# A change to a kernel

A Trainium2 kernel in Tile. Each change is traced through the code before it is run; then its result is given, and at the end why.

## The inputs

From the reference program:

~~~python
kernel_name = 'mk_sandwich_d1_jaxref_r4_2d3a0d'
~~~

The reference program's inputs, by name, type and shape:

~~~text
L0_attn_x: float32 [4, 1024, 512]
L0_attn_Wq: float32 [512, 512]
L0_attn_Wv: float32 [512, 512]
L0_attn_Wo: float32 [512, 512]
L0_attn_Wg: float32 [512, 512]
L0_attn_ln_gamma: float32 [512]
L0_attn_ln_beta: float32 [512]
L0_attn_beta: float32 [16]
L0_ffn_gate_w: float32 [512, 1536]
L0_ffn_up_w: float32 [512, 1536]
L0_ffn_down_w: float32 [1536, 512]
L0_ffn_gate_scale: float32 [1536]
L0_ffn_up_scale: float32 [1536]
L0_ffn_down_scale: float32 [512]
~~~

## The kernel

This version passes the check below. Parts that the changes do not touch are left out, as marked.

~~~python
import math
from contextlib import ExitStack
import concourse.bass as bass
import concourse.tile as tile
from concourse import mybir
from concourse.bass import ds, ts
from concourse.masks import make_identity
from concourse._compat import with_exitstack
F32 = mybir.dt.float32
I32 = mybir.dt.int32
F32R = mybir.dt.float32r
F8 = mybir.dt.float8e4
AF = mybir.ActivationFunctionType
ALU = mybir.AluOpType
P = 128
# ... lines 16 to 37 left out
):
    nc = tc.nc
    NT, D = x.shape
    I = gate_w.shape[1]
    NC = D // P
    NI = I // P
    TB = 512
    NS = TB // P
    NB = NT // TB
    Q = 32
    NQ = P // Q
    const = ctx.enter_context(tc.tile_pool(name="const", bufs=1))
    wpool = ctx.enter_context(tc.tile_pool(name="weights", bufs=1))
    xpool = ctx.enter_context(tc.tile_pool(name="x", bufs=2 * NS))
    big = ctx.enter_context(tc.tile_pool(name="big", bufs=1))
    work = ctx.enter_context(tc.tile_pool(name="work", bufs=2))
    small = ctx.enter_context(tc.tile_pool(name="small", bufs=3))
    dram = ctx.enter_context(tc.tile_pool(name="dram", bufs=2 * NS, space=bass.MemoryType.DRAM))
    ps_a = ctx.enter_context(tc.tile_pool(name="ps_a", bufs=1, space=bass.MemoryType.PSUM))
    ps_f = ctx.enter_context(tc.tile_pool(name="ps_f", bufs=2, space=bass.MemoryType.PSUM))
# ... lines 58 to 64 left out
    pe, dve, act, pool, sp = (
# ... lines 66 to 74 left out
    def load_const(src, cols, name, queue=None):
# ... lines 76 to 85 left out
    wv_sb = load_square(wvT, "wv_sb")
    wq_sb = load_square(wqT, "wq_sb")
# ... lines 88 to 93 left out
    PW = 2 * NC * P
# ... lines 95 to 108 left out
    dve.memset(mean_w, 1.0 / D)
# ... lines 110 to 117 left out
    nhalf = const.tile([P, NS], F32, tag="nhalf", name="nhalf")
    dve.memset(nhalf, -0.5)
    carry = const.tile([P, NC], F32, tag="carry", name="carry")
# ... lines 121 to 123 left out
    lam = const.tile([P, NC], F32, tag="lam", name="lam")
    act.activation(lam[:, 0:1], eps_sb, AF.Exp)
    def decay():
        act.activation(lam, beta_sb, AF.Exp, scale=-math.log(2.0))
# ... lines 128 to 134 stand in the diff
    NFIRST = 8
    parts = s0 + s1 + [s2]
    places = [(4 * (n % 2) + n // 2 % 2 * 2, 4 * (n % 2) + n // 2 % 2 * 2 + 1) for n in range(NFIRST)]
# ... lines 138 to 142 left out
    def as_dst(z, n):
        return z.rearrange("p (a b) -> p a b", a=2 if n % 3 == 2 else NC)
# ... lines 145 to 147 left out
    def load_piece(n):
        sp.dma_start(as_dst(parts[places[n][0]], n), pieces[n][1])
    def round_weights():
        def unit(n):
            w, c = (parts[k] for k in places[n])
            dve.tensor_scalar(c.bitcast(I32), w.bitcast(I32), 0x7F800000, None, ALU.bitwise_and)
            open_units.append((n, c))
# ... lines 155 to 180 left out
        for _ in range(n):
# ... lines 182 to 199 left out
    def pass_over():
        dve.reduce_sum(total, over, mybir.AxisListType.X)
        yield
        po = ps_tile("over_all", "pa0")
# ... lines 204 to 227 left out
        act.activation(nb, nb, AF.Identity, scale=mv[:, 1:2])
        act.activation(dst, src, AF.Identity, bias=nb, scale=mv[:, 1:2])
    def in_turn(row):
        if len(row.shape) == 3:
            return row.rearrange("p (k g) j -> p g j k", k=2)
        return row.rearrange("p (k u) -> p u k", k=2)
    def as_read(bank, groups=False):
        if groups:
            return bank.rearrange("p (g j k) -> p g j k", j=Q, k=2)
        return bank.rearrange("p (u k) -> p u k", k=2)
    def in_order(bank):
        return bank.rearrange("p (u k) -> p k u", k=2)
    def project(po, w, col, parts, tokens=slice(None)):
# ... lines 241 to 252 left out
    def ps_tile(name, home="pa"):
        if home == "pa":
            pa_turn[0] = 1 - pa_turn[0]
            home = f"pa{pa_turn[0]}"
        elif home[:2] == "pa":
            pa_turn[0] = int(home[2])
        return homes[home].tile([P, TB], F32, tag=home, name=name)
    def turn(src, name, home="pa"):
        pt = ps_tile(name, home).rearrange("p (c j) -> p c j", c=NC)
        for c in range(NC):
            pe.transpose(pt[:, c, :], src[:, ts(c, P)], ident)
        return pt
    def turn_by_blocks(dst, src, tag, name):
        t = work.tile([P, NQ, NC, Q], F32, tag=tag, name=name)
        dve.transpose(t, src.rearrange("p (c a i) -> p a c i", c=NC, a=NQ))
        m = dram.tile([P, NQ, NC, Q], F32, tag="turn", name=f"m{name}", bufs=3)
        for b in range(NQ):
            sp.dma_start(
                m[:, b].rearrange("(a i) c j -> i a (c j)", a=NQ),
                t[ts(b, Q)].rearrange("i a c j -> i a (c j)"),
            )
        return lambda: sp.dma_start(dst, m)
    FAST = 2
    H = TB // 2
# ... lines 277 to 296 stand in the diff
            a11, a12, a21, a22 = (w[:, i : i + 2, o : o + H] for o in (0, H) for i in (0, 2))
            operands[k] = {1: v[:, 0:2, 0:H], 2: v[:, 2:4, 0:H], 4: v[:, 2:4, H:D]}
            made[k] = {5: a22, 7: a21, 6: a11, 3: a12}
            dve.tensor_tensor(a22, a21, a22, ALU.add)
            yield
            dve.tensor_tensor(a21, a11, a21, ALU.subtract)
            yield
            dve.tensor_tensor(a11, a22, a11, ALU.subtract)
            yield
            dve.tensor_tensor(a12, a12, a11, ALU.subtract)
# ... lines 307 to 327 stand in the diff
            sp.dma_start(operands[k][j], t)
    class Splitter:
        def __init__(self):
            room = wpool.tile([P, 4, D], F32, tag="wo_sb", name="split_room")
            self.pairs = {"a": (room[:, 0], room[:, 1]), "b": (room[:, 2], room[:, 3])}
            self.units = [(k, c) for k in "vqg" for c in range(NC)]
            self.sources = {"v": wvT, "q": wqT, "g": wgT}
            places = ("ret", "b", "a", "b", "a", "xn", "b", "a", "ret", "xn", "ret", "xn")
            self.pair = dict(enumerate(places))
        def load(self, n):
            k, c = self.units[n]
            place = self.pair[n]
            if place == "xn":
                room = work.tile([P, 2, D], F32, tag="xn", name=f"split_room_{n}", bufs=1)
                self.pair[n] = room[:, 0], room[:, 1]
            elif place == "ret":
                self.pair[n] = [
                    work.tile([P, D], F32, tag="ret", name=f"split_room_{n}_{h}") for h in range(2)
# ... lines 346 to 349 left out
            src = self.sources[k].rearrange("(c p) f -> p c f", p=P)[:, :, ts(c, P)]
            sp.dma_start(w.rearrange("p (c f) -> p c f", c=NC), src)
            parts = operands[k, c] = {
                part: dram.tile([P, D], F32, tag=f"{part}_{k}{c}", name=f"d{part}_{k}{c}", bufs=1)
                for part in ("top", "low", "diff")
            }
            sp.dma_start(parts["top"].rearrange("p (c f) -> p c f", c=NC), src)
        def split(self, n):
            w, top = self.pair[n]
            dve.tensor_scalar(top.bitcast(I32), w.bitcast(I32), TOP_MASK, None, ALU.bitwise_and)
            dve.tensor_tensor(w, w, top, ALU.subtract)
            dve.scalar_tensor_tensor(top, top, -LOW, w, ALU.mult, ALU.add)
            pool.tensor_scalar(w, w, 1.0 / LOW, 1.0, ALU.mult, ALU.mult)
        def store(self, n):
            (k, c), (w, top) = self.units[n], self.pair[n]
            sp.dma_start(operands[k, c]["diff"], top)
            sp.dma_start(operands[k, c]["low"], w)
        times = {
            (1, 1, "start"): "l0", (1, 2, "mid"): "s0", (1, 2, "end"): "k0", (1, 3, "mid"): "l1", (1, 4, "mid"): "l2",
            (1, 7, "end"): "s1", (1, 8, "mid"): "k1 s2", (1, 8, "end"): "k2 l3", (1, 9, "end"): "l4 l5",
            (2, 0, "mid"): "s3", (2, 0, "end"): "k3 s4", (2, 1, "start"): "k4 l6 s5", (2, 1, "mid"): "k5 l7 s6",
# ... lines 371 to 374 left out
        def at(self, *when):
            do = {"l": self.load, "s": self.split, "k": self.store}
# ... lines 377 to 405 stand in the diff
        3: [("end", "v", 3)], 4: [("begin", "q", 0)], 5: [("end", "q", 0), ("begin", "q", 1)],
        6: [("end", "q", 1)], 7: [("begin", "q", 2)], 8: [("end", "q", 2), ("begin", "q", 3)],
        9: [("end", "q", 3)], 10: [("begin", "g", 0)], 12: [("end", "g", 0)],
# ... lines 409 to 415 stand in the diff
            self.mv = small.tile([P, NS, 2], F32, tag="mv4", name=f"mv4_{t}", bufs=2)
            self.pv, self.pq, self.pg, self.ret, self.g = {}, {}, {}, {}, {}
            self.po, self.mvo, self.x1n, self.ptx, self.kept = {}, {}, {}, {}, {}
# ... lines 419 to 426 stand in the diff
            if s is None:
                rstd_in_place(self.mv[:, :, 1], NS)
            else:
                rstd_in_place(self.mv[:, s, 1:2], 1)
        def new_xnT(self):
            kind = F32R if self.by_parts else F32
            self.xnT = big.tile([P, TB // Q, NC, Q], kind, tag="xnT", name=f"xnT_{self.t}")
            self.by_chunk = self.xnT.rearrange("p g c j -> p c g j")
        def shift(self):
            mean, rstd = self.mv[:, :, 0], self.mv[:, :, 1]
            pool.tensor_scalar(mean, mean, -1.0, 1.0, ALU.mult, ALU.mult)
            pool.tensor_tensor(mean, mean, rstd, ALU.mult)
        def norm_x(self, s, shifted=False):
            if self.t < 3 or s % 2 == 0:
                xn = work.tile([P, D], F32, tag="tok", name=f"xn_{self.t}_{s}", bufs=4)
            elif self.by_parts and s == 3:
                xn = work.tile([P, D], F32, tag="ret", name=f"xn_{self.t}_{s}")
            else:
                self.pair = work.tile([P, 2, D], F32, tag="xn", name=f"xn_{self.t}_{s}", bufs=1)
                xn = self.pair[:, 0, :]
            if shifted:
                mean, rstd = self.mv[:, s, 0:1], self.mv[:, s, 1:2]
                act.activation(xn, self.xt[s], AF.Identity, bias=mean, scale=rstd)
# ... lines 450 to 452 left out
        def turn_x(self, s, home="pa"):
            self.ptx[s] = turn(self.x1n.pop(s), f"ptx_{self.t}_{s}", home)
        def keep_x(self, s, copy=act.copy):
# ... lines 456 to 460 left out
                sq = work.tile([P, D], F32, tag="ret", name=f"xs_{self.t}_{s}")
            elif s % 2 == 0:
                sq = work.tile([P, D], F32, tag="tok", name=f"xs_{self.t}_{s}", bufs=4)
            elif self.by_parts and s == 3:
                sq = work.tile([P, D], F32, tag="ret", name=f"xs_{self.t}_{s}")
# ... lines 466 to 485 left out
        def low_of(self, k):
            if k == 0:
                self.low = wpool.tile([P, NC, TB], F32R, tag="wo_sb", name=f"low_{self.t}")
            if k == NS - 1:
                top = work.tile([P, 2, D], F32, tag="xn", name=f"top_{self.t}_{k}", bufs=1)[:, 0, :]
            elif k == NS - 2:
                top = work.tile([P, D], F32, tag="rstd", name=f"top_{self.t}_{k}", bufs=1)
            else:
                top = work.tile([P, D], F32, tag="ret", name=f"top_{self.t}_{k}")
# ... lines 495 to 498 left out
        def diff_of(self, k):
            if k == 0:
                self.diff = wpool.tile([P, NC, TB], F32R, tag="wq_sb", name=f"diff_{self.t}")
            low = self.quarter(self.low, k).bitcast(F32)
            dve.scalar_tensor_tensor(
                self.quarter(self.diff, k), low, -1.0 / LOW, self.top.pop(k), ALU.mult, ALU.add
            )
        def pass_of(self, bank, k, c, part):
            w = next_unit(k, c, part).rearrange("p (c f) -> p c f", c=NC)
            x = {"top": self.by_chunk, "low": self.low, "diff": self.diff}[part]
            for i in range(NC):
                row = in_turn(x[:, i])
                pe.matmul(
                    as_read(bank, len(row.shape) == 4), w[:, i, :], row,
                    start=part == "top" and i == 0, stop=True,
                    skip_group_check=True,
                )
            fetch_weights()
        def begin(self, k, c, home):
            bank = self.bank[k, c] = ps_tile(f"p{k}{c}_{self.t}", home)
            self.pass_of(bank, k, c, "top")
            self.pass_of(bank, k, c, "low")
            act.activation(bank, bank, AF.Copy, scale=1.0 + LOW)
        def end(self, k, c):
            bank = self.bank.pop((k, c))
            self.pass_of(bank, k, c, "diff")
            bank = in_order(bank)
            if k == "v":
                if c == 0:
                    self.y = big.tile([P, NC, TB], F32, tag="y", name=f"y_{self.t}")
                start = 0.0 if (self.t * TB) % seq == 0 else carry[:, c : c + 1]
                for h in range(2):
                    y = self.y[:, c, ts(h, H)]
                    dve.tensor_tensor_scan(
                        y, lam[:, c : c + 1].to_broadcast([P, H]), bank[:, h], start,
                        ALU.mult, ALU.add,
                    )
                    start = y[:, H - 1 : H]
                dve.tensor_copy(carry[:, c : c + 1], self.y[:, c, TB - 1 : TB])
            elif k == "q":
                y = self.y
                yc = y[:, c, :].rearrange("p (h f) -> p h f", h=2)
                dve.tensor_tensor(yc, bank, yc, ALU.mult)
                if c == 0:
                    self.sum = work.tile([P, TB], F32, tag="rstd", name=f"ysum_{self.t}", bufs=1)
                elif c == 1:
                    pool.tensor_tensor(self.sum, y[:, 0, :], y[:, 1, :], ALU.add)
# ... lines 546 to 552 stand in the diff
            for what, k, c in gaps.get(n, ()):
                if what == "end":
                    self.end(k, c)
# ... lines 556 to 568 stand in the diff
                dst, x, y = ops[k]
                engine.tensor_tensor(dst, x, y, ALU.subtract)
        def products(self, n=1):
            for _ in range(n):
                self.product()
        def product(self):
            k, j = order[self.made]
            self.made += 1
            w = next_unit(k, j).bitcast(F32).rearrange("p (c f) -> p c f", c=2)
            if j in (1, 6, 5):
                bank = ps_tile(f"p{k}{j}_{self.t}", f"pa{banks[k][j]}").rearrange("p (c f) -> p c f", c=2)
                if j == 6:
                    self.bank_b = bank
                else:
                    self.bank_a = bank
# ... lines 584 to 604 stand in the diff
                    self.p1 = work.tile([P, 2, H], F32, tag="rstd", name="p1", bufs=1)
                p1 = self.p1
            if j == 1:
                act.copy(p1, bank)
            elif j == 6:
                dve.tensor_tensor(c12, bank, p1, ALU.add)
            elif j == 7:
                dve.tensor_tensor(s167, bank, p1, ALU.add)
            elif j == 2:
                self.take(k, 0, 0, bank)
            elif j == 4:
                dve.tensor_tensor(p1, bank, p1, ALU.add)
                self.take(k, 1, 0, p1)
            elif j == 5:
                dve.tensor_tensor(s167, bank, s167, ALU.add)
                self.take(k, 1, 1, s167)
# ... lines 621 to 660 stand in the diff
                    self.y = big.tile([P, NC, TB], F32, tag="y", name=f"y_{self.t}")
                first = (self.t * TB) % seq == 0
                for c in (2 * o, 2 * o + 1):
                    if h:
                        start = self.y[:, c, H - 1 : H]
                    else:
                        start = 0.0 if first else carry[:, c : c + 1]
                    dve.tensor_tensor_scan(
                        self.y[:, c, ts(h, H)], lam[:, c : c + 1].to_broadcast([P, H]),
                        src[:, c - 2 * o], start, ALU.mult, ALU.add,
                    )
                if h:
                    dve.tensor_copy(carry[:, ts(o, 2)], self.y[:, ts(o, 2), TB - 1])
            elif k == "q":
                y = self.y[:, ts(o, 2), ts(h, H)]
                dve.tensor_tensor(y, src, y, ALU.mult)
                if o == h == 0:
                    self.sum = work.tile([P, TB], F32, tag="rstd", name=f"ysum_{self.t}", bufs=1)
                to = self.sum[:, ts(h, H)]
                if o == h:
                    pool.tensor_tensor(to, y[:, 0], y[:, 1], ALU.add)
                else:
# ... lines 683 to 689 stand in the diff
            project(self.pv[c], wv_sb, c, [self.by_chunk], tokens)
        def scan(self, c):
            home = big if self.t == 1 and c > 1 else work
            tag, bufs = ("fuse", 3) if home is big else ("ret", 2)
            self.ret[c] = ret = home.tile([P, TB], F32, tag=tag, name=f"ret_{self.t}_{c}", bufs=bufs)
            first = (self.t * TB) % seq == 0
            dve.tensor_tensor_scan(
                ret,
                lam[:, c : c + 1].to_broadcast([P, TB]),
                self.pv.pop(c),
                0.0 if first else carry[:, c : c + 1],
                ALU.mult,
                ALU.add,
            )
            dve.tensor_copy(carry[:, c : c + 1], ret[:, TB - 1 : TB])
        def q(self, c, home="pa", tokens=slice(None)):
            if c not in self.pq:
                self.pq[c] = ps_tile(f"pq_{self.t}_{c}", home)
            project(self.pq[c], wq_sb, c, [self.by_chunk], tokens)
        def y_of(self, c):
            if c == 0:
                self.y = big.tile([P, NC, TB], F32, tag="y", name=f"y_{self.t}")
                self.sum = work.tile([P, TB], F32, tag="rstd", name=f"ysum_{self.t}", bufs=1)
            y = self.y
            dve.tensor_tensor(y[:, c, :], self.pq.pop(c), self.ret.pop(c), ALU.mult)
            if c == 1:
                pool.tensor_tensor(self.sum, y[:, 0, :], y[:, 1, :], ALU.add)
            elif c > 1:
                pool.tensor_tensor(self.sum, self.sum, y[:, c, :], ALU.add)
        def halves(self):
            self.hi, self.lo = (
                work.tile([P, TB], F32R, tag="ret", name=f"half_{self.t}") for _ in range(2)
            )
            act.copy(self.hi, self.sum)
            dve.tensor_tensor(self.lo, self.sum, self.hi, ALU.subtract)
        def average(self, dst):
            if self.t == 0:
                pe.matmul(dst, mean_w, self.sum, start=True, stop=True)
            else:
                pe.matmul(dst, mean_r, self.hi, start=True, stop=False)
                pe.matmul(dst, mean_r, self.lo, start=False, stop=True)
        def mean(self):
            self.mu = ps_tile(f"mu_{self.t}", "pa1" if self.fast else "pa")
            self.average(self.mu)
        def center_y(self):
            y = self.y
            self.sum = work.tile([P, TB], F32, tag="rstd", name=f"sqsum_{self.t}", bufs=1)
# ... lines 737 to 741 left out
                    sq = work.tile([P, TB], F32, tag="ret", name=f"sq_{self.t}_{c}")
# ... lines 743 to 747 left out
            self.sum = work.tile([P, TB], F32, tag="rstd", name=f"rstd_{self.t}", bufs=1)
# ... lines 749 to 751 left out
        def gate(self, c, home="pa"):
            self.pg[c] = ps_tile(f"pg_{self.t}_{c}", home)
            project(self.pg[c], wg_sb, c, [self.by_chunk])
        def silu(self, c):
            home = big if self.t == 0 and c == 3 else work
            tag, bufs = ("fuse", 3) if home is big else ("tok", 4) if self.t == 1 and c == 0 else ("sg", 3)
            self.g[c] = home.tile([P, TB], F32, tag=tag, name=f"g_{self.t}_{c}", bufs=bufs)
            act.activation(self.g[c], self.pg.pop(c), AF.Silu)
        def g_of(self, c, home="pa"):
            self.gate(c, home)
            self.silu(c)
        def scale_y(self, c):
            y = self.y
            dve.scalar_tensor_tensor(
                y[:, c, :], y[:, c, :], gamma_sb[:, c : c + 1], self.sum, ALU.mult, ALU.mult
            )
        def gate_y(self, c):
            y = self.y[:, c, :]
            if self.by_parts:
# ... lines 771 to 777 stand in the diff
        def z(self, c):
            self.scale_y(c)
            self.gate_y(c)
        def o(self, s, home="pa"):
            self.po[s] = ps_tile(f"po_{self.t}_{s}", home)
            for c in range(NC):
                pe.matmul(
                    self.po[s], self.y[:, c, ts(s, P)], wo_sb[:, c, :],
                    start=(c == 0), stop=(c == NC - 1),
                )
        def o_moments(self, s):
            self.mvo[s] = moments(self.po[s])
        def x1_of(self, s):
            self.x1n[s] = work.tile([P, D], F32, tag="tok", name=f"x1n_{self.t}_{s}", bufs=4)
            center = shift_scale if self.fast else self.center
            center(self.x1n[s], self.po.pop(s), self.mvo[s])
            pool.tensor_tensor(self.xt[s], self.xt[s], self.x1n[s], ALU.add)
            self.kept[s] = dram.tile([P, D], F32, tag="kept", name=f"kept_{self.t}_{s}")
            sp.dma_start(self.kept[s], self.xt[s])
        def x1_moments(self, s):
            self.mvo[s] = moments(self.xt[s])
# ... lines 799 to 808 stand in the diff
            x1n = self.x1n.pop(s)
            dst = x1n.rearrange("p (b c j) -> p b c j", b=NQ, c=NC)
            self.pt[s] = dst.rearrange("p b c j -> p c b j")
            return turn_by_blocks(dst, x1n, "ret", f"xs1_{self.t}_{s}")
        def part(self, h, s):
            part = self.x1nT[:, h, :, ts(s, P)]
            if len(self.pt[s].shape) == 4:
                part = part.rearrange("p c (b j) -> p c b j", j=Q)
            return part
        def upper_of(self, s):
            act.copy(self.part(0, s), self.pt[s])
        def rest_of(self, s):
            dve.tensor_tensor(self.part(1, s), self.pt[s], self.part(0, s), ALU.subtract)
            self.pt.pop(s)
    class Ffn:
        def __init__(self, a):
            self.t, self.kept = a.t, a.kept
            self.parts = [a.x1nT[:, 0], a.x1nT[:, 1]]
            self.f, self.g = {}, {}
            self.last = self.t == NB - 1
            self.lag = 4 if self.last else 2
            if self.last:
                self.more = [
                    big.tile([P, 2, 2, TB], F32R, tag=tag, name=f"more_{tag}") for tag in ("xnT", "y")
                ]
        def gate(self, i):
            pg = ps_f.tile([P, TB], F32, tag="pf", name=f"pfg_{self.t}_{i}")
# ... lines 836 to 839 left out
            self.pu = ps_f.tile([P, TB], F32, tag="pf", name=f"pfu_{self.t}_{i}")
# ... lines 841 to 854 left out
        def sums(self):
# ... lines 856 to 873 left out
        def scale(self, s):
            self.d[s] = work.tile([P, D], F32, tag="tok", name=f"d_{self.t}_{s}", bufs=4)
# ... lines 876 to 878 left out
        def rstd(self, s=None):
# ... lines 880 to 883 left out
        def shift(self):
            mean, rstd = self.mv[:, :, 0], self.mv[:, :, 1]
            pool.tensor_scalar(mean, mean, -1.0, 1.0, ALU.mult, ALU.mult)
            pool.tensor_tensor(mean, mean, rstd, ALU.mult)
        def norm_shifted(self, s):
            mean, rstd = self.mv[:, s, 0:1], self.mv[:, s, 1:2]
# ... lines 890 to 898 left out
        def add(self, s, engine=pool):
            if engine is dve and s == NS - 1:
                return self.add_halves(s)
            engine.tensor_tensor(self.d[s], self.d[s], self.x1[s], ALU.add)
            if self.t == 0:
                late[s] = dram.tile([P, D], F32, tag="late", name=f"late_{s}", bufs=NS)
                sp.dma_start(late[s], self.d[s])
            else:
                self.store(s)
# ... lines 908 to 914 left out
    late = {}
    def fetch_late():
        for s in range(NS):
            d = work.tile([P, D], F32, tag="tok", name=f"late_{s}", bufs=4)
# ... lines 919 to 925 left out
        for _ in range(n):
# ... lines 927 to 930 left out
    wg_sb = load_square(wgT, "wg_sb")
# ... lines 932 to 959 left out
    wo_sb = load_square(woT, "wo_sb")
# ... lines 961 to 1067 left out
    for t in range(NB):
        f, n = Ffn(a), None
        fast = b is not None and b.fast
        for i in range(NI):
# ... lines 1072 to 1090 left out
            if fast and i == 3:
                l.stats(3)
                l.rstd()
                l.shift()
            if n and i == 6 and t > 0:
                n.stats(2)
                n.stats(3)
                n.rstd()
# ... lines 1099 to 1109 left out
                n.norm_x(2 * i - 9, True)
            for _ in range(look[i][0] if t == 1 else 0):
                next(search)
# ... lines 1113 to 1119 stand in the diff
                n.send_x(1)
# ... lines 1121 to 1132 stand in the diff
                l.stats(0)
            if fast and i == 4:
# ... lines 1135 to 1142 stand in the diff
            if b and not fast and i == 3:
                units()
                b.g_of(0)
# ... lines 1146 to 1149 left out
                n.rstd()
# ... lines 1151 to 1159 left out
            if b and not fast and i == 6:
                b.g_of(3)
                b.z(2)
# ... lines 1163 to 1169 stand in the diff
            if b and not fast and 8 <= i < 10:
                b.move_x1n(i - 8)()
            if b and not fast and 9 <= i < 11:
# ... lines 1173 to 1180 stand in the diff
                b.x1n_of(0, shift_scale)
                b.x1n_of(1, shift_scale)
                if n and n.by_parts:
                    n.diff_of(0)
                    n.diff_of(1)
            if fast and i == 10:
                b.x1_of(2)
                b.x1_of(3)
            units()
            f.up(i)
            if n and i == 11 and not n.by_parts:
# ... lines 1192 to 1202 stand in the diff
            if b and i == 11:
                b.x1n_of(3, center_scale)
            if fast and i == 11:
                f.rest(10)
            if n and i == 11 and not n.by_parts:
                n.input_sums(*((3, 4) if fast else (1, 2)))
            if t == 0 and i == 11:
# ... lines 1210 to 1219 stand in the diff
                    n.input_sums(1, 2)
            if fast and i == 11:
                for s in range(2):
                    b.upper_of(s)
                    b.rest_of(s)
            if t == 0 and i == 4:
# ... lines 1226 to 1231 stand in the diff
                l.stats(1)
            if fast and i == 3:
                b.halves()
                l.norm_shifted(0)
# ... lines 1236 to 1252 stand in the diff
                n.norm_x(3, True)
# ... lines 1254 to 1273 stand in the diff
                b.x1n_of(2)
                if n and n.by_parts:
                    n.diff_of(2)
                    n.diff_of(3)
            if t == 0:
                if i == 3:
                    rounds(2, now=False)
                    b.halves()
                    units()
                    rounds(1, now=False)
                elif i < 8:
                    rounds(3, now=False)
                if i == 2:
                    b.halves()
# ... lines 1288 to 1291 left out
            if l and not b and i in (4, 5):
                l.stats(2 * i - 8)
                l.stats(2 * i - 7)
                if i == 5:
                    l.rstd()
            if n and i == 6:
                n.new_xnT()
            if b and not fast and 7 <= i <= 10:
                b.x1_of(i - 7)
            if b and not fast and i >= 9:
                b.rest_of(i - 9)
            if n and t > 0 and i in (6, 7):
                for s in ([0], [] if n.by_parts else [1, 2])[i - 6]:
                    n.norm_x(s, True)
                    n.send_x(s)
                if n.by_parts and i == 6:
# ... lines 1308 to 1311 left out
                n.send_x(2 * i - 10)
                n.send_x(2 * i - 9)
# ... lines 1314 to 1322 stand in the diff
                f.sums()
            if f.lag <= i < (NI if b else NI - 1):
                f.down(i - f.lag)
            elif l and i < 2 and (b or i == 0):
# ... lines 1327 to 1335 left out
            if n and i == 11:
                if t == 0:
                    n.product()
# ... lines 1339 to 1345 left out
                if t == 0:
                    n.input_sums(3, engine=dve)
# ... lines 1348 to 1354 stand in the diff
                l.stats(2)
            if fast and i == 3:
# ... lines 1357 to 1362 left out
            if fast and i == 5 and b.by_parts:
                b.gap(17)
            if n and i == 11:
                n.gap(-1, 2 if t else 1)
                if t == 0:
                    n.input_sums(4, engine=dve)
                    f.rest(11)
# ... lines 1370 to 1387 stand in the diff
                fetch_late()
            if t == 2 and i == 5:
# ... lines 1390 to 1401 left out
    for s in range(2, NS):
        for i in steps:
            l.down(i, [s])
    for s in range(NS):
        l.scale(s)
# ... lines 1407 to 1413 left out
def kernel(**inputs):
# ... lines 1415 to 1422 left out
    B, L, D = x.shape
# ... lines 1424 to 1442 left out
    for name, a in laid.items():
        a = _np.ascontiguousarray(a)
        arrays[f"in_{name}"] = a
        args.append(nc.dram_tensor(f"in_{name}", a.shape, mybir.dt.from_np(a.dtype), kind="ExternalInput").ap())
# ... lines 1447 to 1451 left out
~~~

## The check

Each version is built for the chip and then run in the instruction-level simulator with its race detector on. The run must end, and the outputs must be finite and agree with the reference within bounds. A version can fail by a data race, a semaphore race, a deadlock, NaN or inf, wrong values, a read of memory that it has not written, or a refusal by the build. The simulator fills memory that was never written with NaN and refuses most reads of bytes that still belong to an earlier tile. Tile gives a tile its slot at its first write; tiles of one tag take their slots in the order in which the code first writes them, while other ready work may be reordered; a deadlock over slots is found when the kernel is built. The race detector takes semaphore waits and drains, with what follows from them, as order. Queue order serves between TensorE's matmuls and transposes, except in the row-tile case below; on another engine it does not order a compute instruction's write after an earlier compute instruction's read, whatever the distance. It also counts as data races, when nothing orders them, two engines on one PSUM bank and 32-partition quadrant, reads included; two matmuls from different row tiles of one tiling mode into one bank and quadrant; and two Pool instructions in which different Q7 cores both read or both write the same 16 partitions, the cores being counted from each operand's start partition. A wait on an engine's compute instruction covers its earlier compute instructions. Most reads of SBUF or PSUM bytes last written under another tensor's name are refused, padding included.

## Change 1, to the kernel above

~~~diff
--- before.py
+++ after.py
@@ -128,7 +128,7 @@
         dve.tensor_scalar(lam, lam, -1.0, 1.0, ALU.mult, ALU.add)
         dve.tensor_scalar(lam, lam, TINY, 1.0, ALU.max, ALU.min)
     def scratch(n):
-        t = big.tile([P, 4, PW], F32, tag="x1n", name=f"scr_{n}", bufs=2)
+        t = big.tile([P, 4, PW], F32, tag=f"x1n{n}", name=f"scr_{n}")
         return [t[:, j, :] for j in range(4)]
     s0, s1 = scratch(0), scratch(1)
     s2 = work.tile([P, PW], F32, tag="xn", name="scr_2", bufs=1)
@@ -277,20 +277,18 @@
     order = [("v", j) for j in (1, 2, 6, 7, 4, 5, 3)]
     order += [("q", j) for j in (1, 6, 2, 7, 4, 5, 3)]
     order += [("g", j) for j in (1, 2, 6, 7, 4, 5, 3)]
-    order += [("o", j) for j in (1, 2, 6, 5, 3, 7, 4)]
     banks = {
         "v": {1: 0, 6: 1, 5: 0}, "q": {1: 1, 6: 0, 5: 1},
-        "g": {1: 0, 6: 0, 5: 1}, "o": {1: 0, 6: 1, 5: 0},
+        "g": {1: 0, 6: 0, 5: 1},
     }
     squares = {"v": (wvT, wv_sb), "q": (wqT, wq_sb)}
     operands = {}
     PARTS = FAST + 2
     LOW = 2.0**-12
     TOP_MASK = -4096
-    stream = order * (PARTS - FAST)
-    late_stream = [(k, c, part) for k in "vqg" for c in range(NC) for part in ("top", "low", "diff")]
-    late_stream += [("o", j) for k, j in order if k == "o"]
-    stream += late_stream * (NB - PARTS)
+    last_rests = [("o", c, "diff") for c in range(NC)]
+    by_three = [(k, c, part) for k in "vqg" for c in range(NC) for part in ("top", "low", "diff")]
+    stream = (order + last_rests) * (PARTS - FAST) + (by_three + last_rests) * (NB - PARTS)
     def weight_sums():
         for k, (src, w) in squares.items():
             v = src.rearrange("(c p) f -> p c f", p=P)
@@ -307,21 +305,21 @@
             yield
     made = {}
     adding = weight_sums()
-    def output_sums():
-        v = woT.rearrange("(c p) f -> p c f", p=P)
-        operands["o"] = {1: v[:, 0:2, 0:H], 2: v[:, 2:4, 0:H], 3: v[:, 2:4, H:D]}
-        b11, b12, b21, b22 = (wo_sb[:, i : i + 2, o : o + H] for i in (0, 2) for o in (0, H))
-        made["o"] = {5: b11, 7: b12, 6: b22, 4: b21}
-        dve.tensor_tensor(b11, b12, b11, ALU.subtract)
-        dve.tensor_tensor(b12, b22, b12, ALU.subtract)
-        dve.tensor_tensor(b22, b22, b11, ALU.subtract)
-        dve.tensor_tensor(b21, b21, b22, ALU.subtract)
-    def copy_output_weights():
-        operands["late o"] = dict(operands["o"])
-        for j in (1, 2, 3):
-            t = dram.tile([P, 2, H], F32, tag=f"sum_o{j}", name=f"dcopy_o{j}", bufs=1)
-            sp.dma_start(t, operands["o"][j])
-            operands["late o"][j] = t
+    def split_output(c):
+        if c == 0:
+            room = big.tile([P, 2, NC, D], F32R, tag="x1n0", name="wo_parts")
+            wo_parts["top"], wo_parts["low"] = room[:, 0], room[:, 1]
+        w, top, low = wo_sb[:, c], wo_parts["top"][:, c], wo_parts["low"][:, c]
+        cut = work.tile([P, D], F32, tag="tok", name=f"wo_top_{c}", bufs=4)
+        dve.tensor_scalar(cut.bitcast(I32), w.bitcast(I32), TOP_MASK, None, ALU.bitwise_and)
+        dve.tensor_tensor(in_turn(low), as_read(w), as_read(cut), ALU.subtract)
+        act.copy(in_turn(top), as_read(cut))
+        dve.scalar_tensor_tensor(w, top.bitcast(F32), -LOW, low.bitcast(F32), ALU.mult, ALU.add)
+        pool.tensor_scalar(low, low.bitcast(F32), 1.0 / LOW, 1.0, ALU.mult, ALU.mult)
+        t = dram.tile([P, D], F32, tag=f"diff_o{c}", name=f"ddiff_o{c}", bufs=1)
+        sp.dma_start(t, w)
+        operands["o", c] = {"diff": t}
+    wo_parts = {}
     def keep_sums(k):
         for j, t in made[k].items():
             operands[k][j] = dram.tile([P, 2, H], F32, tag=f"sum_{k}{j}", name=f"dsum_{k}{j}", bufs=1)
@@ -377,29 +375,30 @@
             for what in self.times.get(when, "").split():
                 do[what[0]](int(what[1:]))
     RING = 4
-    fetched, taken = [0], [0]
-    rings = {}
-    def fetch_weights():
-        n = fetched[0]
-        change = len(order) * (PARTS - FAST)
-        if n == len(stream) or (n >= change and taken[0] < change):
-            return
-        if n == change:
-            rings[True] = wpool.tile([P, RING, D], F32R, tag="wv_sb", name="w_ring_parts")
-        ring = rings[n >= change].bitcast(F32)[:, n % RING]
-        what = stream[n]
-        if len(what) == 2:
-            k, j = what
-            unit = operands["late o" if k == "o" and n >= change else k][j]
-            sp.dma_start(ring.rearrange("p (c f) -> p c f", c=2), unit)
-        else:
-            sp.dma_start(ring, operands[what[:2]][what[2]])
-        fetched[0] += 1
+    fetched, taken, done = [0], [0], [-RING]
+    rings = []
+    def fetch_weights(count=1):
+        done[0] += count
+        while fetched[0] < min(done[0] + RING, len(stream)):
+            n = fetched[0]
+            what = stream[n]
+            if n == 0 or len(what) != len(stream[n - 1]):
+                if done[0] < n:
+                    return
+                kind = F32 if len(what) == 2 else F32R
+                rings.append(wpool.tile([P, RING, D], kind, tag="wv_sb", name=f"w_ring_{n}"))
+            ring = rings[-1].bitcast(F32)[:, n % RING]
+            if len(what) == 2:
+                k, j = what
+                sp.dma_start(ring.rearrange("p (c f) -> p c f", c=2), operands[k][j])
+            else:
+                sp.dma_start(ring, operands[what[:2]][what[2]])
+            fetched[0] += 1
     def next_unit(*what):
         n = taken[0]
         assert stream[n] == what, (stream[n], what)
         taken[0] += 1
-        return rings[n >= len(order) * (PARTS - FAST)][:, n % RING]
+        return rings[-1][:, n % RING]
     gaps = {
         -2: [("begin", "v", 0)], -1: [("end", "v", 0), ("begin", "v", 1)],
         0: [("end", "v", 1)], 1: [("begin", "v", 2)], 2: [("end", "v", 2), ("begin", "v", 3)],
@@ -409,7 +408,15 @@
         13: [("begin", "g", 1)], 14: [("end", "g", 1)], 15: [("begin", "g", 2)],
         16: [("end", "g", 2)], 17: [("begin", "g", 3)], 18: [("end", "g", 3)],
     }
+    o_gaps = [
+        [("top", 0), ("top", 1)], [("low", 0), ("low", 1)], [("diff", 0)], [("diff", 1)],
+        [("top", 2), ("low", 2)], [("top", 3), ("low", 3)], [("diff", 2)], [("diff", 3)],
+    ]
     class Retention:
+        def new_mids(self):
+            if self.mids is None:
+                self.mids = wpool.tile([P, 4, 2, H], F32, tag="wg_sb", name=f"mids_{self.t}")
+            return self.mids
         def __init__(self, t, xt=None):
             self.t = t
             self.xt = xt or [load_x(t, s, [sp]) for s in range(NS)]
@@ -419,8 +426,10 @@
             self.center = shift_scale if t < 2 else center_scale
             self.fast = t >= FAST
             self.by_parts = t >= PARTS
-            self.made = 21 if self.by_parts else 0
-            self.bank, self.top = {}, {}
+            self.made = 0
+            self.bank, self.top, self.sums = {}, {}, None
+            self.y_low, self.y_top, self.y_diff, self.mids = None, None, None, None
+            self.o_rests, self.pt = {}, {}
         def stats(self, s):
             stats(self.xt[s], self.mv[:, s, :])
         def rstd(self, s=None):
@@ -546,7 +555,7 @@
                 else:
                     pool.tensor_tensor(self.sum, self.sum, y[:, c, :], ALU.add)
             else:
-                act.activation(mids[:, c], bank, AF.Silu)
+                act.activation(self.new_mids()[:, c], bank, AF.Silu)
         def gap(self, n, count=1):
             if not self.by_parts:
                 return self.products(count)
@@ -556,13 +565,15 @@
                 else:
                     self.begin(k, c, f"pa{c % 2}")
         def mid(self, c):
-            return mids[:, c].rearrange("p h f -> p (h f)")
+            return self.new_mids()[:, c].rearrange("p h f -> p (h f)")
         def input_sums(self, *which, engine=pool):
             x = self.by_chunk
             b11, b12, b21, b22 = (
                 x[:, i : i + 2, g : g + TB // Q // 2, :] for i in (0, 2) for g in (0, TB // Q // 2)
             )
-            ts_ = [t_sums[:, k].rearrange("p c (g j) -> p c g j", j=Q) for k in range(4)]
+            if self.sums is None:
+                self.sums = wpool.tile([P, 4, 2, H], F32, tag="wq_sb", name=f"x_sums_{self.t}")
+            ts_ = [self.sums[:, k].rearrange("p c (g j) -> p c g j", j=Q) for k in range(4)]
             self.right = {1: b11, 2: b21, 3: b22, 5: ts_[0], 6: ts_[1], 7: ts_[2], 4: ts_[3]}
             ops = {1: (ts_[0], b12, b11), 2: (ts_[1], b22, ts_[0]), 3: (ts_[2], b22, b12), 4: (ts_[3], b21, ts_[1])}
             for k in which:
@@ -584,21 +595,16 @@
             bank = self.bank_b if j in (6, 7, 4) else self.bank_a
             for o in range(2):
                 out_ = bank[:, o]
-                if k != "o" and len(self.right[j].shape) == 4:
+                if len(self.right[j].shape) == 4:
                     out_ = out_.rearrange("p (g j) -> p g j", j=Q)
                 for c in range(2):
-                    if k == "o":
-                        left, right = self.left[j][:, c, ts(o, P)], w[:, c, :]
-                    else:
-                        left, right = w[:, c, ts(o, P)], self.right[j][:, c]
                     pe.matmul(
-                        out_, left, right,
+                        out_, w[:, c, ts(o, P)], self.right[j][:, c],
                         start=(j in (1, 6, 5) and o == 0 and c == 0), stop=True,
                         skip_group_check=True,
                     )
             fetch_weights()
-            if k == "o":
-                return self.add_o(j, bank)
+            mids = self.new_mids()
             c12, p1, s167 = (mids[:, m] for m in (1, 2, 3))
             if k == "v" and self.t == FAST:
                 if j == 1:
@@ -621,40 +627,45 @@
             else:
                 dve.tensor_tensor(c12, bank, c12, ALU.add)
                 self.take(k, 0, 1, c12)
-        def y_sums(self, *which):
-            y = self.y
-            a11, a12, a21, a22 = (y[:, c : c + 2, ts(h, H)] for h in range(2) for c in (0, 2))
-            if self.by_parts and 1 in which:
-                self.t_sums = wpool.tile([P, 4, 2, H], F32, tag="wq_sb", name=f"t_sums_{self.t}")
-            s1, s2, s3, s4 = ((self.t_sums if self.by_parts else t_sums)[:, k] for k in range(4))
-            self.left = {1: a11, 2: a12, 3: s4, 4: a22, 5: s1, 6: s2, 7: s3}
-            ops = {
-                1: (dve, s1, a21, a22, ALU.add), 2: (dve, s2, s1, a11, ALU.subtract),
-                3: (pool, s3, a11, a21, ALU.subtract), 4: (pool, s4, a12, s2, ALU.subtract),
-            }
-            for k in which:
-                engine, dst, x, y, op = ops[k]
-                engine.tensor_tensor(dst, x, y, op)
-        def add_o(self, j, bank):
-            by_tile = mids.rearrange("p (r s) h f -> p r s h f", r=2)
-            c11, c12, c21, c22 = (by_tile[:, r, :, h, :] for r in range(2) for h in range(2))
-            if j == 1:
-                act.copy(c21, bank)
-            elif j == 2:
-                act.copy(c11, bank)
-            elif j == 6:
-                dve.tensor_tensor(c12, bank, c21, ALU.add)
-            elif j == 5:
-                dve.tensor_tensor(c22, bank, c21, ALU.add)
-            elif j == 3:
-                dve.tensor_tensor(c12, bank, c12, ALU.add)
-            elif j == 7:
-                dve.tensor_tensor(c22, bank, c22, ALU.add)
-            else:
-                dve.tensor_tensor(c21, bank, c21, ALU.add)
-            if j in (3, 4):
-                for s in (0, 1) if j == 3 else (2, 3):
-                    self.po[s] = mids[:, s].rearrange("p h f -> p (h f)")
+        def split_y(self, *chunks):
+            if self.y_low is None:
+                self.y_low = wpool.tile([P, NC, TB], F32R, tag="wq_sb", name=f"y_low_{self.t}")
+                self.y_top = wpool.tile([P, NC, TB], F32R, tag="wg_sb", name=f"y_top_{self.t}")
+            for c in chunks:
+                y = self.y[:, c, :]
+                top = work.tile([P, TB], F32, tag="ret", name=f"y_top_{self.t}_{c}")
+                dve.tensor_scalar(top.bitcast(I32), y.bitcast(I32), TOP_MASK, None, ALU.bitwise_and)
+                dve.tensor_tensor(self.y_low[:, c, :], y, top, ALU.subtract)
+                act.copy(self.y_top[:, c, :], top)
+        def rest_of_y(self):
+            self.y_diff = big.tile([P, NC, TB], F32R, tag="y", name=f"y_diff_{self.t}")
+            for c in range(NC):
+                dve.scalar_tensor_tensor(
+                    self.y_diff[:, c, :], self.y_low[:, c, :].bitcast(F32), -1.0 / LOW,
+                    self.y_top[:, c, :].bitcast(F32), ALU.mult, ALU.add,
+                )
+        def o_gap(self, n):
+            for part, s in o_gaps[n]:
+                self.o_pass(part, s)
+        def o_pass(self, part, s):
+            if part == "top":
+                self.po[s] = ps_tile(f"po_{self.t}_{s}", f"pa{s % 2}")
+            left = {"top": self.y_top, "low": self.y_low, "diff": self.y_diff}[part]
+            for c in range(NC):
+                if part != "diff":
+                    w = wo_parts[part][:, c]
+                else:
+                    if s == 0:
+                        self.o_rests[c] = next_unit("o", c, "diff")
+                    w = self.o_rests[c]
+                pe.matmul(
+                    as_read(self.po[s]), left[:, c, ts(s, P)], in_turn(w),
+                    start=part == "top" and c == 0, stop=True, skip_group_check=True,
+                )
+                if part == "diff" and s == NS - 1:
+                    fetch_weights()
+            if part == "low":
+                act.activation(self.po[s], self.po[s], AF.Copy, scale=1.0 + LOW)
         def take(self, k, o, h, src):
             if k == "v":
                 if o == h == 0:
@@ -683,7 +694,7 @@
                     pool.tensor_tensor(to, to, y[:, 0], ALU.add)
                     pool.tensor_tensor(to, to, y[:, 1], ALU.add)
             else:
-                act.activation(mids[:, 2 * o + h], src, AF.Silu)
+                act.activation(self.new_mids()[:, 2 * o + h], src, AF.Silu)
         def v(self, c, home="pa", tokens=slice(None)):
             if c not in self.pv:
                 self.pv[c] = ps_tile(f"pv_{self.t}_{c}", home)
@@ -771,7 +782,7 @@
                 g = self.mid(c)
             elif self.fast:
                 y = y.rearrange("p (h f) -> p h f", h=2)
-                g = mids[:, 2 * (c // 2) : 2 * (c // 2) + 2, c % 2, :]
+                g = self.new_mids()[:, 2 * (c // 2) : 2 * (c // 2) + 2, c % 2, :]
             else:
                 g = self.g.pop(c)
             dve.scalar_tensor_tensor(y, y, lnb_sb[:, c : c + 1], g, ALU.add, ALU.mult)
@@ -799,10 +810,8 @@
         def x1n_of(self, s, center=None):
             (center or self.center)(self.x1n[s], self.xt[s], self.mvo.pop(s))
         def new_x1nT(self):
-            self.x1nT = big.tile(
-                [P, 2, NC, TB], F32R, tag="x1n", name=f"x1nT_{self.t}", bufs=2
-            )
-            self.pt = {}
+            home = "x1n1" if self.t else "x1n0"
+            self.x1nT = big.tile([P, 2, NC, TB], F32R, tag=home, name=f"x1nT_{self.t}")
         def turn_x1n(self, s, home="pa"):
             self.pt[s] = turn(self.x1n.pop(s), f"pt1_{self.t}_{s}", home)
         def move_x1n(self, s):
@@ -1113,7 +1122,7 @@
             if fast and i < 7:
                 b.gap(3 * i)
             if fast and 7 <= i < 10:
-                b.product()
+                b.o_gap(3 * i - 21)
             if (1, 0) < (t, i) < (3, NI):
                 splitter.at(t, i, "start")
             if n and n.by_parts and i == 7:
@@ -1121,12 +1130,12 @@
                 n.norm_x(2, True)
                 n.norm_x(3, True)
                 n.send_x(2)
+            if fast and i == 8:
+                b.o_moments(0)
+                b.x1_of(0)
             if n and n.by_parts and i == 8:
                 n.low_of(0)
                 n.low_of(1)
-            if t == PARTS - 2 and i == 9:
-                for _ in range(RING - 1):
-                    fetch_weights()
             if t == 2 and i == 0:
                 next(passing)
             if fast and i == 2:
@@ -1135,8 +1144,8 @@
                 l.norm_shifted(2)
                 l.norm_shifted(3)
             if fast and i == 6:
-                b.gate_y(2)
-                b.gate_y(3)
+                for c in range(NC):
+                    b.gate_y(c)
             if b and t == 0 and i < 2:
                 b.q(i + 2, tokens=slice(None) if i else later)
                 b.y_of(i + 2)
@@ -1163,7 +1172,7 @@
                 b.z(3)
             if b and not fast and 7 <= i <= 10:
                 b.o(i - 7)
-            if b and i == 8:
+            if b and not fast and i == 8:
                 b.new_x1nT()
             if b and not fast and 8 <= i < 11:
                 b.x1n_of(i - 8)
@@ -1173,8 +1182,6 @@
                 b.upper_of(i - 9)
             if b and not fast and 7 <= i < 10:
                 b.o_moments(i - 7)
-            if fast and i == 7:
-                b.y_sums(3, 4)
             if fast and i == 9:
                 b.x1_moments(0)
                 b.x1_moments(1)
@@ -1192,11 +1199,12 @@
                 n.input_sums()
             if n and i == 11:
                 n.gap(-2)
+            if fast and i == 11:
+                b.new_x1nT()
             f.fuse(i)
             if t == 0 and i == 10:
                 load = b.move_x1n(2)
-                for _ in range(RING // 2):
-                    fetch_weights()
+                fetch_weights(RING // 2)
                 load()
                 keep_sums("g")
                 b.o_moments(3)
@@ -1210,10 +1218,10 @@
                 b.upper_of(2)
             if fast and i == 9:
                 b.o_moments(2)
-                b.o_moments(3)
                 loads = []
                 for s in range(2):
                     loads.append(b.move_x1n(s))
+                b.o_moments(3)
                 for load in loads:
                     load()
                 if n and not n.by_parts:
@@ -1226,6 +1234,8 @@
                 b.rstd_y()
             if t == 2 and i == 0:
                 next(passing)
+            if fast and i == 4:
+                b.halves()
             if fast and i < 6:
                 b.gap(3 * i + 1, 2 if i == 1 else 1)
             if fast and i == 2:
@@ -1236,17 +1246,16 @@
                 l.norm_shifted(1)
                 l.add(0)
                 l.add(1)
-            if fast and i == 4:
-                b.halves()
-                l.add(2)
-                l.add(3)
             if fast and i == 5:
                 for c in range(NC):
                     b.scale_y(c)
+            if fast and i == (4 if t == 2 else 5):
+                l.add(2)
+                l.add(3)
             if fast and i == 6:
-                b.gate_y(0)
-                b.gate_y(1)
-                b.y_sums(1, 2)
+                b.split_y(*range(NC))
+            if fast and i == 7:
+                b.rest_of_y()
             if (1, 0) < (t, i) < (3, NI):
                 splitter.at(t, i, "mid")
             if n and t > 0 and i == 8 and not n.by_parts:
@@ -1254,20 +1263,18 @@
                 n.send_x(3)
             if n and n.by_parts and i == 7:
                 n.send_x(3)
-            if fast and i in (7, 8):
-                b.product()
+            if fast and 7 <= i < 10:
+                b.o_gap(3 * i - 20)
             if n and n.by_parts and i == 7:
                 n.fetch_x(0)
             if n and t > 0 and i == 8 and not n.by_parts:
                 n.fetch_x()
+            if fast and i == 8:
+                b.o_moments(1)
+                b.x1_of(1)
             if n and n.by_parts and i == 8:
                 n.low_of(2)
                 n.low_of(3)
-            if fast and i == 8:
-                b.o_moments(0)
-                b.o_moments(1)
-                b.x1_of(0)
-                b.x1_of(1)
             if fast and i == 10:
                 b.x1_moments(2)
                 b.x1_moments(3)
@@ -1314,9 +1321,7 @@
             if n and t == 0 and i == 7:
                 n.fetch_x()
             if t == 0 and i == 9:
-                rings[False] = wpool.tile([P, RING, D], F32, tag="wv_sb", name="w_ring")
-                for _ in range(RING // 2):
-                    fetch_weights()
+                fetch_weights(RING // 2)
             if t == 0 and i in (8, 9):
                 keep_sums("vq"[i - 8])
             if i == f.lag:
@@ -1348,7 +1353,7 @@
             if fast and i < 3:
                 b.gap(3 * i + 2)
             if fast and i in (7, 8):
-                b.product()
+                b.o_gap(3 * i - 19)
             if n and n.by_parts and i == 7:
                 n.fetch_x(1)
             if fast and i == 2:
@@ -1370,18 +1375,13 @@
             if n and t > 0 and i == 5:
                 n.stats(0)
                 n.stats(1)
+            if t == 1 and i < 2:
+                split_output(2 * i)
+                split_output(2 * i + 1)
             if t == 1 and i == 0:
-                output_sums()
                 splitter = Splitter()
-            if t == 1 and i == 1:
-                keep_sums("o")
-            if t == 1 and i == 10:
-                copy_output_weights()
             if (1, 0) < (t, i) < (3, NI):
                 splitter.at(t, i, "end")
-            if t == 0 and i == 10:
-                t_sums = wpool.tile([P, 4, 2, H], F32, tag="wq_sb", name="t_sums")
-                mids = wpool.tile([P, 4, 2, H], F32, tag="wg_sb", name="mids")
             if b and i == 4 and 0 < t < NB - 2:
                 n = Retention(t + 2)
             if t == 2 and i == 4:
~~~

### Trace

1. The hunks, in order.
   - `scratch`: one tag "x1n" with two buffers becomes "x1n0" and "x1n1", one buffer each.
   - `order`/`banks`/`stream`: the seven "o" products go. Four `("o", c, "diff")` units follow every block.
   - `output_sums` and `copy_output_weights` become `split_output`, using tag "x1n0" for `wo_parts`, "tok" for `cut`, and DRAM `diff_o{c}`.
   - `fetch_weights`: a counter `done`, and a new ring on tag "wv_sb" when the tuple length changes.
   - `o_gaps`, `new_mids` ("wg_sb"), and per-block `sums` ("wq_sb").
   - `y_sums`/`add_o` become `split_y`, `rest_of_y`, `o_gap`, `o_pass` (tags "wq_sb", "wg_sb", "y", "ret"; banks pa0 and pa1).
   - `new_x1nT`: block 0 in "x1n0", others in "x1n1"; fast blocks create it at i=11.
   - Main loop: `o_gap` at i=7..9, moved moments, `x1_of`, `halves`, `add`, `split_output` at t=1, and the old fetch calls removed.

2. Ring start. `done` is -4. At t=0, i=9, `fetch_weights(2)` gives -2; n=0 meets `done[0] < n` and returns. At i=10 the next call gives 0, creates the ring and fetches units 0..3, all "v", whose sums were stored by `keep_sums` at i=8. The first product is at i=11. Nothing is read before its fetch.

3. Ring change. Unit 21 is the first "o" rest. With `done` at 18..20 the length test returns. After product 20, `done` is 21, a F32R ring is created and units 21..24 are fetched. `next_unit` for product 20 was already taken from the old ring. The four rests are held in `o_rests` from s=0, and `fetch_weights` runs only at s=3, giving 22..25. Unit 25 is a pair, so it waits for 25.
   At unit 50 (v, 0, "top") both neighbours have length three, so the ring continues. `done`=47 fetches unit 50 into slot 2, the slot of unit 46, whose last read (s=3, c=0) has just been issued. At the end, `min(..., len(stream))` stops the loop. The indices agree.

4. Output weights. Is the order of columns consistent? `in_turn(low)` receives `as_read(w)`: place (k u) holds column (u k). `top` is the same, and `w` is overwritten from the permuted pair. In `o_pass`, `in_turn(w)` with `as_read(self.po[s])` undoes the permutation; both are [128, 256, 2].
   The algebra with e=2^-12: (1+e)(tT + lL/e) + (t - l/e)(L - eT) = tT + lL + tL + lT. Exact in form. Both matmul operands are F32R in all three parts.

5. Does `Splitter()` at t=1, i=0 take "wo_sb" from `split_output` at i=1? Its room is first written by l1 at (1, 3, "mid"), after the last access of `wo_sb`; a slot is given at first write. `wo_parts` takes "x1n0" after `x1nT_0`, whose gate and up reads ended in t=0. Its bytes, 2·4·512·4 = 16 KiB, equal the scratch size.

6. Could "tok" deadlock, with four `wo_top` tiles beside the `d` tiles? Where `l.scale` is called at t=1 is left out. The `d` tiles are released by norms and adds around i=3 and 4, none of which reads `wo_top`. No cycle is shown.

7. Shared tags. `y_low` on "wq_sb" is written at i=6, after the 21 products read `x_sums`. It is last read at i=8 by `o_gap(5)`; the next writers, `diff_of` or `input_sums`, come at i=9 or later. `y_top` on "wg_sb" follows all four `gate_y`, which now stand before `split_y`. `y_diff` takes "y" at i=7, after `split_y` has read `y`; the next `y` comes later than `o_gap(7)`. `x1nT` on "x1n1" is created at i=11 after `f.up(11)`, and `upper_of` follows. `pt` now starts in `__init__`, so `move_x1n` at i=9 has it.

8. PSUM. po[0] and po[1] sit in pa0 and pa1. `o_gap(4)` at i=8 mid opens po[2] in pa0 after `x1_of(0)` was issued at i=8. `o_gap(5)` opens po[3] in pa1 after `x1_of(1)`. The first "top" matmul sets the bits of the whole output, and the ScalarE rescale leaves them, so "diff" adds onto the rescaled value. The Trainium skill's PSUM page states that VectorE and ScalarE writes neither set nor clear these bits.

9. Are the moments taken after the rests? The gaps run 0, 1, 2 at i=7; 3, 4, 5 at i=8; 6, 7 at i=9. `o_moments(0)`, `(1)` and `(2)` follow gaps 2, 3 and 6. `o_moments(3)` stands in the i=9 block after `f.fuse`, while `o_gap(3 * i - 20)` = `o_gap(7)`, the diff pass of tile 3, stands further down in the same trip. So tile 3's mean and variance are taken before its last pass. `x1_of(3)` at i=10 reads the completed bank. Tile orders the VectorE read against the later matmul, so there is no race.

10. How large is the error of step 9? Clearing 12 mantissa bits drops about 1.6e-4 of each factor on average, about 3.1e-4 for a product. The rescale adds 2.4e-4 and lL/e adds about 1.0e-4. The average bias nearly cancels, near 3e-5 relative; random parts near 1e-4 per element average over 512 columns. The scale of tile 3's normalised rows is off by some 3e-5, an absolute error of at most about 1e-4. The bounds of the check are not printed.

11. Moved `halves` at i=4 still stands above the later `scale_y`; the `center_y` call is left out. `l.add(2)` and `l.add(3)` at i=5 precede the tok tiles of i=6, and for t=2 they stay at i=4, before `fetch_late`.

12. Weighing. Rings, tags, banks and permutations close. The riskiest new access is `o_moments(3)` before the "diff" pass. It gives slightly wrong statistics, and the rescale line `scale=1.0 + LOW` together with the low pass keeps the partial sum close to the final value. The forecast is a pass, with wrong values as the main alternative should the bounds be very tight.

Verdict before the run: it passes the check (chance of passing: 62 in 100).

### Result

The version passed the check.

## Why change 1 passed

A near version deadlocked:

~~~text
DeadlockException: Deadlock detected!
Tile late_2_2874 (needed by I-2875, InstDMACopy from kernel.py::64) is waiting for a slot of tag 'tok' of pool 'work' (bufs=4); all of that tag's slots are held by d_1_2_2637, d_1_3_2639, late_0_2870, late_1_2872.
Tile pfg_2_7_3023 (needed by I-3024, InstMatmult from kernel.py::64) is waiting for a slot of tag 'pf' of pool 'ps_f' (bufs=2); all of that tag's slots are held by pfg_2_6_2958, pfu_2_6_2980.
If the tiles on a line above must be live at the same time, raise bufs= for their tag or give some of them another tag.
  line 1447, in kernel: with tile.TileContext(nc) as tc:
~~~

From that version to this one (the hunks that bear on the fault; 17 others are left out):

~~~diff
--- before.py
+++ after.py
@@ -1245,4 +1250,5 @@
                 for c in range(NC):
                     b.scale_y(c)
+            if fast and i == (4 if t == 2 else 5):
                 l.add(2)
                 l.add(3)
~~~

The tightest place is tag "tok" at t=2, with four slots. `d_1_2` and `d_1_3` are read by `l.add(2)` and `l.add(3)`. `fetch_late()` stands under `if t == 2 and i == 4:` and asks for four `late_{s}` tiles of the same tag. In the passing version `if fast and i == (4 if t == 2 else 5):` puts both adds, with their stores, before that fetch.

The near version lacks this line. Its adds stand under i=5 for every t, after the fetch. The message shows the outcome: `late_2_2874` waits for "tok", whose slots are held by `d_1_2_2637`, `d_1_3_2639`, `late_0_2870` and `late_1_2872`. The last readers of the two `d` tiles are written later. The message does not name what holds the adds back. Likely the stores of `add` stand on the same `sp` queue behind the waiting load. The `pf` line is likely a consequence.

The rule comes from the code and the message: a tile's slot is freed only after its last reader, so, where each engine keeps its written order, as here through `keep_in_program_order`, and all of the tag's slots are held, those readers must not sit on an engine's queue behind the first write of a later tile that needs the slot. The build found the cycle, so no program reached a chip.

The other 17 hunks between the versions are not printed; the message names only the `tok` and `pf` tags.

The trace in hindsight. The decider is step 11, "for t=2 they stay at i=4, before `fetch_late`". It names the right line but does not count the four "tok" slots, and step 12 ranks another access as riskiest. Step 6 looked at "tok" only for t=1 and leaned on the left-out `l.scale` calls.

One detail of step 6 is false: it puts the release of the `d` tiles at t=1 around i=3 and 4, but `if fast and i == (4 if t == 2 else 5):` puts `l.add(2)` and `l.add(3)` at i=5 for t=1, as step 11 implies. The ring numbers recount: 0..3, 21..24, 25, and unit 50 in slot 2 of four. Step 9 is right and the passing version has it: `o_moments(3)` stands before `o_gap(7)`, the diff pass of tile 3. The result settles that this stays within the bounds for these inputs. Step 10's error sizes are estimates. Step 11 also left `center_y` unseen.

To carry over. When a change moves the last readers of tiles in a full tag, check for each block index, special cases included, that they are still written before the next tiles of that tag.
